# A change to a kernel

A Trainium2 kernel in raw Bass. Each change is traced through the code before it is run; then its result is given, and at the end why.

## The inputs

From the reference program:

~~~python
kernel_name = 'mk_xattn_ffn_d2_seqx_r8_9faff1'
~~~

The reference program's inputs, by name, type and shape:

~~~text
x: float32 [4, 256, 256]
ctx_512: float32 [4, 256, 64]
L0_xattn_Wq: float32 [64, 64]
L0_xattn_Wk: float32 [64, 64]
L0_xattn_gamma_raw: float32 []
L0_ffn_gate_w: float32 [1024, 256]
L0_ffn_up_w: float32 [1024, 256]
L0_ffn_down_w: float32 [256, 1024]
L1_xattn_Wq: float32 [2048, 256]
L1_xattn_w_kc_q: float32 [16, 128, 192]
L1_xattn_w_kc_kv: float32 [16, 128, 64]
L1_xattn_W_qr: float32 [16, 192, 64]
L1_xattn_W_kr: float32 [16, 64, 64]
L1_xattn_Wo: float32 [256, 2048]
L1_ffn_weight: float32 [256, 256]
L1_ffn_scale: float32 [256]
L1_ffn_expert_masks: float32 [32, 256, 256]
L1_ffn_router_w: float32 [32, 256]
~~~

## The kernel

This version passes the check below. Parts that the changes do not touch are left out, as marked.

~~~python
from contextlib import ExitStack
import numpy as np
import concourse.bass as bass
from concourse import mybir
P = 128
F32 = mybir.dt.float32
F16 = mybir.dt.float16
F8 = mybir.dt.float8e4
U32 = mybir.dt.uint32
ALU = mybir.AluOpType
ACT = mybir.ActivationFunctionType
AX_X = mybir.AxisListType.X
B, S, D = 4, 256, 256
T = S // P
C = D // P
DC = 64
TOPK = int(S * 0.3)
ROUNDS = (TOPK + 7) // 8
I = 1024
BLK = 32
H, HK, DQ, R = 16, 128, 192, 64
PAIRS = H // 2
J = 2 * DQ // P
E = 32
EC = 2
NEC = E // EC
EF = 4
EPS = 1e-5
FP8_MAX = 448.0
EXP_BITS = 0x7F800000
ROUND4 = 1.5 * 2.0 ** 20
MIN_NORMAL = 2.0 ** -6
ROUND_INT = 1.5 * 2.0 ** 23
class Count:
    def __init__(self, sem, per_batch, setup=0):
        self.sem, self.per_batch, self.setup = sem, per_batch, setup
    def at(self, b, k):
        return b * self.per_batch + self.setup + k
class Bank:
    def __init__(self, tensor, filled, drained):
        self.tensor, self.filled, self.drained, self.turn = tensor, filled, drained, {}
    def free(self, key):
        return self.turn[key]
    def done(self, key):
        return self.turn[key] + 1
def tensor_order():
    steps = [("adjacency", 0)]
    steps += [("fold_q", n) for n in range(H // 2)]
    steps += [("adjacency_turn", 0)]
    steps += [("fold_k", n) for n in range(2 * J)]
    steps += [("fold_o", n) for n in range(4)]
    steps += [("turn_w", m, n) for m in range(2) for n in range(4)]
    steps += [("ffn_in", 0)] + [("ffn_up", 0, u) for u in range(4)]
    steps += [("turn_w", 2, n) for n in range(4)]
    for t in range(T):
        steps += [("hidden_turn", 0, t), ("ffn_down", 0, t)]
    for b in range(B):
        more = b + 1 < B
        experts = experts_beside(b)
        steps += [("keys_turn", b), ("x_turn", b)]
        if b >= 2:
            steps += [("expert", b - 2, FILLS - 1)]
        steps += [("project_first", b, 0), ("project", b, 0)]
        if more:
            steps += [("adjacency", b + 1)]
        steps += [("to_keys", b, 0), ("project_first", b, 1), ("project", b, 1)]
        if b >= 1:
            steps += [("att_out", b - 1)]
        for p in range(PAIRS):
            first, second = BESIDE[min(b, 1)][p] if more else ([], [])
            steps += [("scores", b, p)]
            if p >= 1:
                steps += [("context", b, p - 1)]
            if p + 1 < PAIRS:
                steps += [("to_keys", b, p + 1)]
            if p + 2 < PAIRS:
                steps += [("project_first", b, p + 2)]
            steps += [("expert", b - 1, f) for f in experts[p][0]]
            if p + 2 < PAIRS:
                steps += [("project", b, p + 2)]
            if p == 0 and b >= 1:
                steps += [("moe_turn", b - 1)]
            steps += [(name, b + 1, *args) for name, *args in first]
            steps += [("expert", b - 1, f) for f in experts[p][1]]
            steps += [("attn_turn", b, p, 0)]
            if p == 0 and b >= 1:
                steps += [("logits", b - 1)]
            steps += [("expert", b - 1, f) for f in experts[p][2]]
            steps += [(name, b + 1, *args) for name, *args in second]
            steps += [("expert", b - 1, f) for f in experts[p][3]]
            steps += [("attn_turn", b, p, 1)]
        if b >= 1:
            steps += [("expert", b - 1, FILLS - 2)]
        steps += [("context", b, PAIRS - 1)]
    steps += [("expert", B - 2, FILLS - 1), ("att_out", B - 1), ("moe_turn", B - 1), ("logits", B - 1)]
    steps += [("expert", B - 1, f) for f in range(FILLS)]
    return steps
BESIDE = [{
    0: ([], []),
    1: ([], []),
    2: ([], [('adjacency_turn',)]),
    3: ([], []),
    4: ([('ffn_in',)], [('ffn_up', 0), ('ffn_up', 1)]),
    5: ([('ffn_up', 2)], [('ffn_up', 3)]),
    6: ([('hidden_turn', 0)], []),
    7: ([('ffn_down', 0), ('hidden_turn', 1)], [('ffn_down', 1)]),
# ... lines 107 to 116 left out
VECTOR_BESIDE = [{
# ... lines 118 to 135 left out
POOL_BESIDE = [{
# ... lines 137 to 154 left out
NORM_STEP = [3, 3]
EXPERTS_LAST = [
# ... lines 157 to 164 left out
EXPERTS = [
# ... lines 166 to 173 left out
def experts_beside(b):
    none = ([], [], [], [])
    if b == 0:
        return [none] * PAIRS
    return [none] + (EXPERTS_LAST if b == B - 1 else EXPERTS)
FILLS = T * E // EF
def banks_of(name, *args):
    if name == "fold_q":
        return [("S0", "S1"), ("GA", "UA")][args[0] % 2]
    if name == "fold_o":
        return [("QC", "S0")[args[0] % 2]]
    if name == "fold_k":
        return [("TP", "QC")[args[0] % 2]]
    if name == "attn_turn" and args[2] == 1 and args[1] < 4 and args[0] < B - 1:
        return ["UA"]
    if name == "project_first":
        return []
    if name == "turn_w":
        return [("GA", "UA")[args[1] % 2]]
    if name == "expert":
        return ("GA", "UA") if args[0] >= B - 2 and args[1] % T == 0 else ("S0", "S1")
    return {
        "adjacency": ["GA", "UA"], "adjacency_turn": ["GA"], "ffn_in": ["UA"], "ffn_up": ["GA", "UA"],
        "hidden_turn": ["GA", "UA"], "ffn_down": ["GA"], "keys_turn": ["TP"], "x_turn": ["TP"],
        "project": ["QB"], "to_keys": ["QC"], "scores": ["S0", "S1"], "attn_turn": ["TP"], "context": ["QB"],
        "att_out": ["QC"], "moe_turn": ["TP"], "logits": ["QC"],
    }[name]
def build(nc, x, ctx_nat, ctx_t, adj_wq, adj_wk, gamma, gate_w, up_w, down_w, att_wq, kc_q, kc_kv,
          qr_t, kr_t, wo_t, moe_w, moe_scale, moe_masks, router, cos_q, sin_q, cos_k, sin_k, ident,
          rank, out):
    ctx = ExitStack()
    with ctx:
        def sb(name, cols, dt=F32, parts=P):
            return ctx.enter_context(nc.sbuf_tensor(name, [parts, cols], dt))
        def count(name, per_batch, setup=0):
            return Count(ctx.enter_context(nc.semaphore(name)), per_batch, setup)
        def bank(name, cols):
            return Bank(ctx.enter_context(nc.psum_tensor(name, [P, cols], F32)),
                        ctx.enter_context(nc.semaphore(name + "_filled")),
                        ctx.enter_context(nc.semaphore(name + "_drained")))
        def v3(ap, n):
            return ap.rearrange("p (a b) -> p a b", a=n)
# ... lines 216 to 258 left out
        def part(cols):
            at[0] += cols
            return reg[:, at[0] - cols:at[0]]
# ... lines 262 to 269 left out
        cT = part(PAIRS * S)
# ... lines 271 to 283 left out
        ex, df, rk = (route[:, i * T * E:(i + 1) * T * E] for i in range(1, 4))
        raw_q = reg[:, 0:H * DQ]
        raw_qr = reg[:, 3072:3072 + H * DQ]
        raw_kv = reg[:, 6144:6144 + H * DC]
        raw_kr = reg[:, 7168:7168 + H * 2 * DC]
        raw_wq = wM[:, 0:H * D]
        raw_wo = wE[:, :].bitcast(F32)
        nat = [wU[:, :], wD[:, :], reg[:, 9216:11264]]
        wmag = [ffn[:, 0:2048], masks[:, :], reg[:, 3072:5120]]
        wA_full = [ffn[:, 2048:2816], ffn[:, 2816:3584]]
        wscale = [wsc[:, 0:64], wsc[:, 64:128]]
        QB = bank("qb", 1024)
        S0 = bank("s0", 512)
        S1 = bank("s1", 512)
        QC = bank("qc", 512)
        TP = bank("tp", 512)
        GA = bank("ga", 512)
        UA = bank("ua", 512)
        by_name = {"QB": QB, "S0": S0, "S1": S1, "QC": QC, "TP": TP, "GA": GA, "UA": UA}
        order = tensor_order()
        for step in order:
            for name in banks_of(*step):
                turns = by_name[name].turn
                turns[step] = len(turns)
        def bank_of(*step):
            return by_name[banks_of(*step)[0]]
        def both_banks(*step):
            return [by_name[name] for name in banks_of(*step)]
        ld_x, ld_cxt, ld_cxn = (count(n, 16) for n in ("ld_x", "ld_cxt", "ld_cxn"))
        ld_adj = count("ld_adj", 0, 16 * 4)
        ld_nat = [count(f"ld_nat{i}", 0, 16) for i in range(3)]
# ... lines 315 to 370 left out
        def ln_small(i):
            o = 24 * i
            st = small[:, o:o + 12].rearrange("p (t s) -> p t s", t=T)
            mv = small[:, o + 12:o + 16].rearrange("p (t s) -> p t s", t=T)
            return st, mv, small[:, o + 16:o + 18], small[:, o + 18:o + 20], small[:, o + 20:o + 22], small[:, o + 22:o + 24]
        @block.sync
        def _(sp):
            def load_a(b):
                sp.wait_ge(y2_ready.sem, y2_ready.at(b, 0))
                sp.dma_start(v3(xb[:, :], T), x[b].rearrange("(t p) d -> p t d", p=P)).then_inc(ld_x.sem, 16)
                if b >= 1:
                    sp.wait_ge(GA.filled, GA.done(("adjacency", b - 1)))
                sp.dma_start(cxt[:, :], ctx_t[b]).then_inc(ld_cxt.sem, 16)
            def load_b(b):
                if b == 0:
                    sp.wait_ge(UA.filled, UA.done(("fold_q", H // 2 - 1)))
                else:
                    sp.wait_ge(kv_ready.sem, kv_ready.at(b, 0))
                sp.dma_start(v3(cxn, T), ctx_nat[b].rearrange("(t p) d -> p t d", p=P)).then_inc(ld_cxn.sem, 16)
# ... lines 390 to 429 left out
        def _(pe):
            def mm(dst, lhsT, rhs, start=True, stop=True, check=True):
                return nc.tensor.matmul(dst, lhsT, rhs, start=start, stop=stop, skip_group_check=not check)
            def turn(dst, src):
                return nc.tensor.transpose(dst, src, idn[:, :])
            def fold_q(n):
                if n == 0:
                    pe.wait_ge(ld_fold_q.sem, 32)
                for c, k in enumerate(both_banks("fold_q", n)):
                    pe.wait_ge(k.drained, k.free(("fold_q", n)))
                    for hh in range(2):
                        h = 2 * n + hh
                        last = mm(k.tensor[:, hh * DQ:(hh + 1) * DQ],
                                  raw_wq[:, h * D + c * P:h * D + (c + 1) * P], raw_q[:, h * DQ:(h + 1) * DQ])
                    last.then_inc(k.filled, 1)
            def fold_k(n):
                j, half = divmod(n, 2)
                k = bank_of("fold_k", n)
                if n == 0:
                    pe.wait_ge(ld_fold_k.sem, 48)
                pe.wait_ge(k.drained, k.free(("fold_k", n)))
                for a in range(4):
                    o = k.tensor[:, a * P:(a + 1) * P]
# ... lines 453 to 457 left out
            def fold_o(n):
                k = bank_of("fold_o", n)
                if n == 0:
                    pe.wait_ge(ld_fold_o.sem, 32)
                pe.wait_ge(k.drained, k.free(("fold_o", n)))
                for pp in range(2):
                    for hh in range(2):
                        h = 4 * n + 2 * pp + hh
                        last = mm(k.tensor[hh * 64:(hh + 1) * 64, pp * D:(pp + 1) * D],
                                  raw_kv[:, h * DC:(h + 1) * DC], raw_wo[:, h * D:(h + 1) * D])
                last.then_inc(k.filled, 1)
            def turn_w(m, n):
                k = bank_of("turn_w", m, n)
                pe.wait_ge(w_ready.sem, m + 1)
                pe.wait_ge(k.drained, k.free(("turn_w", m, n)))
                for a in range(4):
                    if m < 2:
# ... lines 475 to 481 left out
            def adjacency(b):
                key = ("adjacency", b)
                if b == 0:
                    pe.wait_ge(ld_adj.sem, 64)
                pe.wait_ge(ld_cxt.sem, ld_cxt.at(b, 16))
                pe.wait_ge(GA.drained, GA.free(key))
                mm(GA.tensor[0:DC, 0:S], awq[:, :], cxt[:, :])
                mm(GA.tensor[0:DC, S:2 * S], awk[:, :], cxt[:, :]).then_inc(GA.filled, 1)
                pe.wait_ge(GA.drained, GA.done(key))
                pe.wait_ge(UA.drained, UA.free(key))
                for t in range(T):
                    last = mm(UA.tensor[:, t * S:(t + 1) * S], qk0[:, t * P:(t + 1) * P], qk0[:, S:2 * S])
                last.then_inc(UA.filled, 1)
            def adjacency_turn(b):
                pe.wait_ge(am_ready.sem, am_ready.at(b, T))
                pe.wait_ge(GA.drained, GA.free(("adjacency_turn", b)))
                for r in range(T):
                    for c in range(T):
                        last = turn(GA.tensor[:, r * S + c * P:r * S + (c + 1) * P], am[:, c * S + r * P:c * S + (r + 1) * P])
                last.then_inc(GA.filled, 1)
            def ffn_in(b):
                pe.wait_ge(hq_ready.sem, hq_ready.at(b, 1))
                pe.wait_ge(UA.drained, UA.free(("ffn_in", b)))
                for c in range(C):
                    for t in range(T):
                        last = turn(UA.tensor[:, c * S + t * P:c * S + (t + 1) * P], hq[:, t * D + c * P:t * D + (c + 1) * P])
                last.then_inc(UA.filled, 1)
            def ffn_up(b, u):
# ... lines 510 to 515 left out
                for k, w in ((GA, wG), (UA, wU)):
                    pe.wait_ge(k.drained, k.free(key))
                    for c in range(C):
                        last = mm(k.tensor[:, :], xqT[:, c * S + t * P:c * S + (t + 1) * P],
                                  w[:, c * I + half * 512:c * I + (half + 1) * 512], c == 0, c == C - 1)
                    last.then_inc(k.filled, 1)
            def hidden_turn(b, t):
                key = ("hidden_turn", b, t)
                pe.wait_ge(hq_ready.sem, hq_ready.at(b, 2 + t))
                for k, j0 in ((GA, 0), (UA, 4)):
                    pe.wait_ge(k.drained, k.free(key))
                    for j in range(4):
                        last = turn(k.tensor[:, j * P:(j + 1) * P], hq[:, (j0 + j) * P:(j0 + j + 1) * P])
                    last.then_inc(k.filled, 1)
            def ffn_down(b, t):
                pe.wait_ge(GA.drained, GA.free(("ffn_down", b, t)))
                if b == 0 and t == 0:
                    pe.wait_ge(UA.drained, UA.done(("turn_w", 2, 3)))
                pe.wait_ge(UA.drained, UA.done(("hidden_turn", b, t)))
                for j in range(I // P):
                    last = mm(GA.tensor[:, 0:D], hqT[:, j * P:(j + 1) * P], wD[:, j * D:(j + 1) * D], j == 0, j == I // P - 1)
                last.then_inc(GA.filled, 1)
            def keys_turn(b):
                kvn = kvns[b % 2]
                pe.wait_ge(kv_ready.sem, kv_ready.at(b, 1))
                pe.wait_ge(TP.drained, TP.free(("keys_turn", b)))
                for t in range(T):
                    last = turn(TP.tensor[:, t * P:(t + 1) * P], kvn[:, t * P:(t + 1) * P])
                last.then_inc(TP.filled, 1)
            def turn_x(key, ready):
                b = key[1]
                pe.wait_ge(ready.sem, ready.at(b, T))
                pe.wait_ge(TP.drained, TP.free(key))
                for c in range(C):
                    for t in range(T):
                        last = turn(TP.tensor[:, c * S + t * P:c * S + (t + 1) * P], xnat[:, t * D + c * P:t * D + (c + 1) * P])
                last.then_inc(TP.filled, 1)
            def x_turn(b):
                turn_x(("x_turn", b), xn3_ready)
            def moe_turn(b):
                turn_x(("moe_turn", b), xn4_ready)
            def project_tile(p, j, x_turned=None):
                parts = [(wx, xx, c) for wx, xx in ((wA_hi, xT_hi), (wA_lo, xT_hi), (wA_hi, xT_lo)) for c in range(C)]
                for i, (wx, xx, c) in enumerate(parts):
                    if x_turned is not None and i == 2 * C:
                        pe.wait_ge(TP.drained, TP.done(x_turned))
                    o = c * H * DQ + (J * p + j) * P
                    last = mm(QB.tensor[:, j * S:(j + 1) * S], wx[:, o:o + P], xx[:, c * S:(c + 1) * S],
                              i == 0, i == len(parts) - 1)
                return last
            def project_first(b, p):
                if p == 0:
                    pe.wait_ge(xT_hi_ready.sem, xT_hi_ready.at(b, 1))
                    if b == 0:
                        pe.wait_ge(wA_ready.sem, H // 2)
                pe.wait_ge(QB.drained, QB.free(("project", b, p)))
                project_tile(p, 0, ("x_turn", b) if p == 0 else None)
            def project(b, p):
                for j in range(1, J):
                    last = project_tile(p, j)
                last.then_inc(QB.filled, 1)
            def to_keys(b, p):
                pe.wait_ge(QB.drained, QB.done(("project", b, p)))
                pe.wait_ge(QC.drained, QC.free(("to_keys", b, p)))
                o = QC.tensor
                def w(g, j):
                    m0 = ((g * PAIRS + p) * J + j) * P
                    return wM[:, m0:m0 + P]
                def q(g, j):
                    return qcs[:, (g * J + j) * S:(g * J + j + 1) * S]
                mm(o[:, 0:S], w(0, 1), q(0, 1), True, False, check=False)
                mm(o[:, 0:S], w(1, 1), q(1, 1), False, False, check=False)
                for g in range(2):
                    mm(o[0:DC, 0:S], w(g, 0)[:, 0:DC], q(g, 0), False, False, check=False)
                    last = mm(o[DC:P, 0:S], w(g, 2)[:, DC:P], q(g, 2), False, g == 1, check=False)
                last.then_inc(QC.filled, 1)
            def scores(b, p):
                pe.wait_ge(QC.drained, QC.done(("to_keys", b, p)))
                for k in (S0, S1):
                    pe.wait_ge(k.drained, k.free(("scores", b, p)))
                for t in range(T):
                    for hh, k in enumerate((S0, S1)):
                        r = slice(hh * DC, (hh + 1) * DC)
                        last = mm(k.tensor[:, t * S:(t + 1) * S], qk[r, t * P:(t + 1) * P], key[r, :])
                        if t == T - 1:
                            last.then_inc(k.filled, 1)
            def attn_turn(b, p, hh):
                pe.wait_ge(attn_ready.sem, attn_ready.at(b, 2 * p + hh + 1))
                k = bank_of("attn_turn", b, p, hh)
                pe.wait_ge(k.drained, k.free(("attn_turn", b, p, hh)))
                for c in range(T):
                    for t in range(T):
                        last = turn(k.tensor[:, c * S + t * P:c * S + (t + 1) * P],
                                    attn[p % 2][:, (2 * hh + t) * S + c * P:(2 * hh + t) * S + (c + 1) * P])
                last.then_inc(k.filled, 1)
            def context(b, p):
                kvn = kvns[b % 2]
                for hh in range(2):
                    k = bank_of("attn_turn", b, p, hh)
                    pe.wait_ge(k.drained, k.done(("attn_turn", b, p, hh)))
                pe.wait_ge(QB.drained, QB.free(("context", b, p)))
                for hh in range(2):
                    for c in range(T):
                        last = mm(QB.tensor[DC * hh:DC * (hh + 1), 0:S], kvn[:, c * 2 * DC:c * 2 * DC + DC],
                                  attT[:, (2 * hh + c) * S:(2 * hh + c + 1) * S], c == 0, c == T - 1)
                last.then_inc(QB.filled, 1)
            def att_out(b):
                pe.wait_ge(QB.drained, QB.done(("context", b, PAIRS - 1)))
                pe.wait_ge(QC.drained, QC.free(("att_out", b)))
                for t in range(T):
                    for p in range(PAIRS):
                        last = mm(QC.tensor[:, t * D:(t + 1) * D], cT[:, p * S + t * P:p * S + (t + 1) * P],
                                  wF[:, p * D:(p + 1) * D], p == 0, p == PAIRS - 1)
                last.then_inc(QC.filled, 1)
            def logits(b):
                pe.wait_ge(TP.drained, TP.done(("moe_turn", b)))
                pe.wait_ge(QC.drained, QC.free(("logits", b)))
                for t in range(T):
                    for c in range(C):
                        last = mm(QC.tensor[:, t * E:(t + 1) * E], x4T[:, c * S + t * P:c * S + (t + 1) * P],
                                  rtr[:, c * E:(c + 1) * E], c == 0, c == C - 1)
                last.then_inc(QC.filled, 1)
            def expert(b, f):
                q, t = divmod(f, T)
                if f == 0:
                    pe.wait_ge(mask_used.sem, NEC)
                    pe.wait_ge(xhi_ready.sem, xhi_ready.at(b, 1))
                    pe.wait_ge(xlo_ready.sem, xlo_ready.at(b, 1))
                for half, k in enumerate(both_banks("expert", b, f)):
                    e = EF * q + 2 * half
                    pe.wait_ge(k.drained, k.free(("expert", b, f)))
                    for c in range(C):
                        for i, src in enumerate((xhi, xlo)):
                            last = mm(k.tensor[:, :], src[:, c * S + t * P:c * S + (t + 1) * P],
                                      wE[:, (c * E + e) * D:(c * E + e + 2) * D], c == 0 and i == 0, c == C - 1 and i == 1)
                    last.then_inc(k.filled, 1)
# ... lines 652 to 657 left out
        def _(act):
            def drain(bank, key, dst, src):
                act.wait_ge(bank.filled, bank.done(key))
                nc.scalar.copy(dst, src).then_inc(bank.drained, 1)
            def fold_q(n):
                w = 2 * DQ
                if n >= 2:
                    act.wait_ge(wA_ready.sem, n - 1)
                for c, k in enumerate(both_banks("fold_q", n)):
                    act.wait_ge(k.filled, k.done(("fold_q", n)))
                    nc.scalar.copy(wA_full[n % 2][:, c * w:(c + 1) * w], k.tensor[:, 0:w]).then_inc(wA_copy.sem, 1)
                    nc.scalar.copy(v3(wA_hi[:, :], C)[:, c, n * w:(n + 1) * w], k.tensor[:, 0:w]).then_inc(k.drained, 1)
            def fold_k(n):
                j, half = divmod(n, 2)
                k = bank_of("fold_k", n)
                act.wait_ge(k.filled, k.done(("fold_k", n)))
                src = k.tensor[:, :].rearrange("p (a g d) -> p g a d", a=4, g=2)
                dst = wM[:, :].rearrange("p (g a j m) -> p g a j m", g=2, a=PAIRS, j=J)[:, :, 4 * half:4 * half + 4, j, :]
                for lo, hi, col in {0: ((0, P, 0),), 1: ((0, 64, 0), (64, P, DC)), 2: ((0, P, DC),)}[j]:
                    for g in range(2):
                        last = nc.scalar.copy(dst[lo:hi, g, :, col:col + DC], src[lo:hi, g])
                last.then_inc(k.drained, 1)
            def fold_o(n):
                k = bank_of("fold_o", n)
                drain(k, ("fold_o", n), wF[:, n * 512:(n + 1) * 512], k.tensor[:, 0:512])
            def turn_w(m, n):
                k = bank_of("turn_w", m, n)
                drain(k, ("turn_w", m, n), (wG, wU, wD)[m][:, n * 512:(n + 1) * 512], k.tensor[:, :])
            def norm(b, i, dst, src, ready):
                _, _, r, nb, a1, b1 = ln_small(i)
                scale, bias = (a1, b1) if i == 0 else (r, nb)
                act.wait_ge(ln_ready[i].sem, ln_ready[i].at(b, ln_ready[i].per_batch))
                for t in range(T):
                    nc.scalar.activation(dst[:, t * D:(t + 1) * D], src[:, t * D:(t + 1) * D], ACT.Identity,
                                         bias=bias[:, t:t + 1], scale=scale[:, t:t + 1]).then_inc(ready.sem, 1)
            def adjacency(b):
                drain(GA, ("adjacency", b), qk0[:, :], GA.tensor[0:DC, :])
            def adjacency_tanh(b):
                act.wait_ge(UA.drained, UA.done(("adjacency", b)))
                nc.scalar.activation(th[:, :], sim[:, :], ACT.Tanh, scale=1.0 / 32).then_inc(th_ready.sem, 1)
            def ffn_in(b):
                drain(UA, ("ffn_in", b), xqT, UA.tensor[:, :])
            def ffn_up(b, u):
                act.wait_ge(GA.filled, GA.done(("ffn_up", b, u)))
                act.wait_ge(UA.drained, UA.free(("ffn_up", b, u)))
                nc.scalar.activation(sg[:, :], GA.tensor[:, :], ACT.Tanh, scale=0.5).then_inc(thg_ready.sem, 1)
            def hidden_turn(b, t):
                drain(GA, ("hidden_turn", b, t), hqT[:, 0:512], GA.tensor[:, :])
                drain(UA, ("hidden_turn", b, t), hqT[:, 512:1024], UA.tensor[:, :])
            def keys_turn(b):
                drain(TP, ("keys_turn", b), key, TP.tensor[:, 0:S])
            def x_turn(b):
                act.wait_ge(TP.filled, TP.done(("x_turn", b)))
                nc.scalar.copy(xT_hi, TP.tensor[:, :]).then_inc(xT_hi_ready.sem, 1)
            def to_keys(b, p):
                drain(QC, ("to_keys", b, p), qk, QC.tensor[:, 0:S])
            def attn_turn(b, p, hh):
                k = bank_of("attn_turn", b, p, hh)
                drain(k, ("attn_turn", b, p, hh), attT[:, hh * 512:(hh + 1) * 512], k.tensor[:, :])
            def softmax(b, p):
                for k in range(4):
                    s = (S0, S1)[k // 2]
                    if k % 2 == 0:
                        act.wait_ge(nmax_ready.sem, nmax_ready.at(b, 2 * p + k // 2 + 1))
                    o = 4 * (p % 2) + k
                    nc.scalar.activation(attn[p % 2][:, k * S:(k + 1) * S], s.tensor[:, (k % 2) * S:(k % 2 + 1) * S], ACT.Exp,
                                         bias=nmax[:, o:o + 1], accum_out=ssum[:, o:o + 1])\
                        .then_inc(exp_done.sem if k % 2 == 0 else s.drained, 1)
            def context(b, p):
                if b >= 1:
                    act.wait_ge(QC.filled, QC.done(("att_out", b - 1)))
                drain(QB, ("context", b, p), cT[:, p * S:(p + 1) * S], QB.tensor[:, 0:S])
            def moe_turn(b):
                if b == 0:
                    act.wait_ge(mask_used.sem, NEC)
                drain(TP, ("moe_turn", b), x4T, TP.tensor[:, :])
                act.wait_ge(TP.drained, TP.done(("moe_turn", b)))
                nc.scalar.copy(xhi[:, :], x4T).then_inc(xhi_ready.sem, 1)
            def route_exp(b):
                act.wait_ge(rt_step.sem, rt_step.at(b, 2))
                nc.scalar.activation(ex, df, ACT.Exp).then_inc(ex_done.sem, 1)
            def expert(b, m):
                key = ("expert", b, T * m)
                if m == 0:
                    act.wait_ge(rt_step.sem, rt_step.at(b, 7))
                    if b >= 1:
                        act.wait_ge(stored.sem, stored.at(b, 0))
                for half, k in enumerate(both_banks(*key)):
                    n = 2 * m + half
                    act.wait_ge(k.filled, k.done(key))
                    if n > 0 and summed.at(b, max(n - 2, 0)) > 0:
                        act.wait_ge(summed.sem, summed.at(b, max(n - 2, 0)))
                    for i in range(2):
                        e = EF * m + 2 * half + i
                        dst = acc[:, 0, i] if n == 0 else scaled[half][:, i * D:(i + 1) * D]
                        ins = nc.scalar.activation(dst, k.tensor[:, i * D:(i + 1) * D], ACT.Copy, scale=selw[:, 0, e:e + 1])
                    ins.then_inc(k.drained, 1)
            def moe_norm(b):
                act.wait_ge(QC.drained, QC.done(("att_out", b)))
                norm(b, 3, xnat, x3, xn4_ready)
            act.wait_ge(ld_adj.sem, 64)
# ... lines 759 to 778 left out
                turn_w(2, n)
            for t in range(T):
                hidden_turn(0, t)
            for b in range(B):
                more = b + 1 < B
                keys_turn(b)
                norm(b, 2, xnat, x2[b % 2], xn3_ready)
                if b >= 2:
                    expert(b - 2, FILLS // T - 1)
                x_turn(b)
                if more:
                    adjacency(b + 1)
                to_keys(b, 0)
                if more:
                    adjacency_tanh(b + 1)
                    norm(b + 1, 0, y2, xb, y2_ready)
                experts = experts_beside(b)
                def experts_of(fills):
                    for f in fills:
                        if f % T == 0:
                            expert(b - 1, f // T)
                beside = {"ffn_in": ffn_in, "ffn_up": ffn_up, "hidden_turn": hidden_turn}
                for p in range(PAIRS):
                    first, second = BESIDE[min(b, 1)][p] if more else ([], [])
                    if p >= 1:
                        context(b, p - 1)
                    softmax(b, p)
                    if p == 0 and b >= 1:
                        moe_norm(b - 1)
                    if p + 1 < PAIRS:
                        to_keys(b, p + 1)
                    if p == NORM_STEP[min(b, 1)] and more:
                        norm(b + 1, 1, xn, x1, xn_ready)
                    if p == 0 and b >= 1:
                        moe_turn(b - 1)
                    experts_of(experts[p][0])
                    for name, *args in first:
                        if name in beside:
                            beside[name](b + 1, *args)
                    experts_of(experts[p][1])
                    attn_turn(b, p, 0)
                    experts_of(experts[p][2])
                    for name, *args in second:
                        if name in beside:
                            beside[name](b + 1, *args)
                    experts_of(experts[p][3])
                    attn_turn(b, p, 1)
                    if p == 0 and b >= 1:
                        route_exp(b - 1)
                context(b, PAIRS - 1)
            expert(B - 2, FILLS // T - 1)
            moe_norm(B - 1)
            moe_turn(B - 1)
            route_exp(B - 1)
            for m in range(FILLS // T):
                expert(B - 1, m)
        @block.vector
        def _(dve):
            def quantise(step, q0, free, f0, src, dst, mag, scale, blocks, part=None):
                def blk(ap):
                    return v3(ap, blocks)
                if part != 1:
# ... lines 841 to 843 left out
                    if f0 > 0:
                        dve.wait_ge(free.sem, f0)
                    nc.vector.tensor_scalar(scale, amax[:, 0:blocks], 1.0 / FP8_MAX, 1e-30,
                                            ALU.mult, ALU.max).then_inc(step.sem, 1)
# ... lines 848 to 860 left out
            def round_off(b, n, dst, mag):
                dve.wait_ge(q_step.sem, q_step.at(b, 8 * n + 7))
                nc.vector.tensor_tensor(dst, dst, mag, ALU.subtract).then_inc(q_step.sem, 1)
            def quantise_w(m):
                if m == 2:
                    dve.wait_ge(QC.filled, QC.done(("fold_k", 2 * J - 1)))
                quantise(w_step, w0[m], w_ready, m - 1, nat[m], nat[m], wmag[m], wscale[m % 2], 64)
                if m == 1:
                    dve.wait_ge(w_step.sem, w0[m] + 7)
                    nc.vector.tensor_tensor(nat[m], nat[m], wmag[m], ALU.subtract).then_inc(w_step.sem, 1)
            def quantise_in(b):
                quantise(q_step, q_step.at(b, 0), hq_ready, hq_ready.at(b, 0), xn, qy[:, 0:512], qm[:, 0:512], qsc[:, 0:16], 16)
                round_off(b, 0, qy[:, 0:512], qm[:, 0:512])
            def quantise_hidden(b, t, part=None):
                n = 1 + t
                quantise(q_step, q_step.at(b, 8 * n), hq_ready, hq_ready.at(b, n), hid, qy, qm, qsc[:, 0:32], 32, part)
                if part != 0:
                    round_off(b, n, qy, qm)
            def stats(b, i, src):
                st, mv = ln_small(i)[:2]
                for t in range(T):
                    nc.vector.bn_stats(st[:, t, :], src[:, t * D:(t + 1) * D]).then_inc(ln_stats[i].sem, 1)
                for t in range(T):
                    dve.wait_ge(ln_stats[i].sem, ln_stats[i].at(b, t + 1))
                    nc.vector.bn_aggr(mv[:, t, :], st[:, t, :]).then_inc(ln_mv[i].sem, 1)
            def adjacency(b):
                dve.wait_ge(UA.filled, UA.done(("adjacency", b)))
                nc.vector.tensor_copy(sim[:, :], UA.tensor[:, :]).then_inc(UA.drained, 1)
                dve.wait_ge(ld_x.sem, ld_x.at(b, 16))
                stats(b, 0, xb)
# ... lines 891 to 906 left out
            def masked(b):
                dve.wait_ge(th1_ready.sem, th1_ready.at(b, 1))
                for t in range(T):
                    thr = top[:, t * 8 + (TOPK - 1) % 8:t * 8 + (TOPK - 1) % 8 + 1]
                    dve.wait_ge(topk_step.sem, topk_step.at(b, len(topk) - T + 1 + t))
                    nc.vector.scalar_tensor_tensor(am[:, t * S:(t + 1) * S], sim[:, t * S:(t + 1) * S], thr,
                                                   th[:, t * S:(t + 1) * S], ALU.is_ge, ALU.mult).then_inc(am_ready.sem, 1)
            def adjacency_out(b):
                key = ("adjacency_turn", b)
                dve.wait_ge(am_ready.sem, am_ready.at(b, T))
                dve.wait_ge(GA.filled, GA.done(key))
                nc.vector.tensor_tensor(am[:, :], am[:, :], GA.tensor[:, :], ALU.add).then_inc(GA.drained, 1)
                dve.wait_ge(GA.drained, GA.done(key))
                dve.wait_ge(y2_ready.sem, y2_ready.at(b, T))
                dve.wait_ge(gam_ready.sem, 2)
                nc.vector.scalar_tensor_tensor(x1[:, :], am[:, :], gam[:, 3:4], y2[:, :], ALU.mult, ALU.add).then_inc(x1_ready.sem, 1)
                dve.wait_ge(x1_ready.sem, x1_ready.at(b, 1))
                stats(b, 1, x1)
            def ffn_in(b):
                dve.wait_ge(xn_ready.sem, xn_ready.at(b, T))
                if b == 0:
                    dve.wait_ge(w_ready.sem, 1)
                quantise_in(b)
# ... lines 930 to 942 left out
            def ffn_down(b, t):
                dve.wait_ge(GA.filled, GA.done(("ffn_down", b, t)))
                if b >= 2:
                    dve.wait_ge(QC.drained, QC.done(("att_out", b - 2)))
                nc.vector.tensor_tensor(x2[b % 2][:, t * D:(t + 1) * D], x1[:, t * D:(t + 1) * D], GA.tensor[:, 0:D],
                                        ALU.add).then_inc(GA.drained, 1)
                if t == T - 1:
                    dve.wait_ge(GA.drained, GA.done(("ffn_down", b, t)))
                    stats(b, 2, x2[b % 2])
            def low(dst, src, hi):
                return nc.vector.tensor_tensor(dst, src, hi, ALU.subtract)
            def x_turn(b):
                dve.wait_ge(xT_hi_ready.sem, xT_hi_ready.at(b, 1))
                low(xT_lo, TP.tensor[:, :], xT_hi).then_inc(TP.drained, 1)
            def rotate(b, p):
                key = ("project", b, p)
                if p == 0:
                    dve.wait_ge(ld_tab.sem, 112)
                dve.wait_ge(QB.filled, QB.done(key))
                if p >= 1:
                    dve.wait_ge(QC.filled, QC.done(("to_keys", b, p - 1)))
                for g, tab in enumerate((cosq, sinq)):
                    nc.vector.tensor_tensor(qcs[:, g * J * S:(g + 1) * J * S], QB.tensor[:, 0:J * S], tab[:, :],
                                            ALU.mult).then_inc(qc_ready.sem if g == 0 else QB.drained, 1)
            def row_max(b, p):
                for hh, k in enumerate((S0, S1)):
                    o = 4 * (p % 2) + 2 * hh
                    dve.wait_ge(k.filled, k.done(("scores", b, p)))
                    nc.vector.tensor_reduce(nmax[:, o:o + 2], v3(k.tensor[:, :], T), AX_X, ALU.max,
                                            negate=True).then_inc(nmax_ready.sem, 1)
            def row_sum(b, p):
                o = 4 * (p % 2)
                dve.wait_ge(S0.drained, S0.done(("scores", b, p)))
                dve.wait_ge(S1.drained, S1.done(("scores", b, p)))
                nc.vector.reciprocal(rsum[:, o:o + 4], ssum[:, o:o + 4]).then_inc(rsum_ready.sem, 1)
            def att_out(b):
                dve.wait_ge(QC.filled, QC.done(("att_out", b)))
                dve.wait_ge(o_ready.sem, o_ready.at(b, 0))
                nc.vector.tensor_tensor(x3, x2[b % 2][:, :], QC.tensor[:, :], ALU.add).then_inc(QC.drained, 1)
                dve.wait_ge(QC.drained, QC.done(("att_out", b)))
                stats(b, 3, x3)
# ... lines 984 to 986 left out
                def wide(s):
                    return s.unsqueeze(2).to_broadcast([P, T, E])
# ... lines 989 to 1009 left out
            def expert(b, m):
                t = T - 1
                key = ("expert", b, T * m + t)
                if m == 0:
                    dve.wait_ge(rt_step.sem, rt_step.at(b, 7))
                    dve.wait_ge(stored.sem, stored.at(b, 0))
                banks = both_banks(*key)
                for i in range(EF):
                    e, chain, k = EF * m + i, i % 2, banks[i // 2]
                    src, w = k.tensor[:, chain * D:(chain + 1) * D], selw[:, t, e:e + 1]
                    if chain == 0:
                        dve.wait_ge(k.filled, k.done(key))
                    if i == 2:
                        dve.wait_ge(acc_step.sem, acc_step.at(b, 2 * m + 1))
                    elif i == 3:
                        dve.wait_ge(banks[0].drained, banks[0].done(key))
                    elif m > 0 and i == 0:
                        dve.wait_ge(acc_step.sem, acc_step.at(b, 2 * m))
                    elif m > 0:
                        before = ("expert", b, T * (m - 1) + t)
                        dve.wait_ge(banks[1].drained, banks[1].done(before))
                    if m == 0 and i < 2:
                        ins = nc.vector.tensor_scalar(acc[:, t, chain], src, w, None, ALU.mult)
                    else:
                        ins = nc.vector.scalar_tensor_tensor(acc[:, t, chain], src, w, acc[:, t, chain], ALU.mult, ALU.add)
                    ins.then_inc(acc_step.sem if chain == 0 else k.drained, 1)
# ... lines 1036 to 1073 left out
                def experts_of(fills):
                    for f in fills:
                        if f % T == 1:
                            expert(b - 1, f // T)
# ... lines 1078 to 1080 left out
                    def first_stream(gap):
                        for name, *args in VECTOR_BESIDE[min(b, 1)][p][gap] if more else []:
                            steps[name](b + 1, *args)
# ... lines 1084 to 1112 left out
        def _(pool):
            def ts(dst, src, s1, s2, o1, o2=None):
                if o2 is None:
                    return nc.gpsimd.tensor_scalar(dst, src, s1, None, o1)
                return nc.gpsimd.tensor_scalar(dst, src, s1, s2, o1, o2)
            def dequant(ready, src, dst, scale, blocks):
                nc.gpsimd.tensor_tensor(v3(dst, blocks), v3(src, blocks),
                                        scale.unsqueeze(2).to_broadcast([P, blocks, BLK]), ALU.mult).then_inc(ready.sem, 1)
            def dequant_w(m):
                pool.wait_ge(w_step.sem, w0[m + 1])
                if m != 1:
                    nc.gpsimd.tensor_tensor(nat[m], nat[m], wmag[m], ALU.subtract).then_inc(w_rounded.sem, 1)
                    pool.wait_ge(w_rounded.sem, 1 + m // 2)
                dequant(w_ready, nat[m], nat[m], wscale[m % 2], 64)
# ... lines 1127 to 1143 left out
            def adjacency(b):
                pool.wait_ge(th_ready.sem, th_ready.at(b, 1))
                ts(th[:, :], th[:, :], 1.0, None, ALU.add).then_inc(th1_ready.sem, 1)
                rstd(b, 0)
            def ffn_in(b):
                if b >= 1:
                    pool.wait_ge(UA.filled, UA.done(("hidden_turn", b - 1, 1)))
                pool.wait_ge(q_step.sem, q_step.at(b, 8))
                dequant(hq_ready, qy[:, 0:512], hq[:, 0:512], qsc[:, 0:16], 16)
            def ffn_up(b, t):
                pool.wait_ge(UA.filled, UA.done(("ffn_in", b) if t == 0 else ("hidden_turn", b, 0)))
                pool.wait_ge(q_step.sem, q_step.at(b, 8 * (2 + t)))
                dequant(hq_ready, qy, hq, qsc[:, 0:32], 32)
            def keys(b):
                pool.wait_ge(ld_cxn.sem, ld_cxn.at(b, 16))
                pool.wait_ge(ld_tab.sem, 112)
                if b == 0:
                    pool.wait_ge(UA.filled, UA.done(("turn_w", 2, 3)))
                hw = DC // 2
                a, r = v3(kvtmp[:, 0:T * DC], T), v3(kvtmp[:, T * DC:2 * T * DC], T)
                c3, cs, sn = v3(cxn, T), v3(cosk[:, :], T), v3(sink[:, :], T)
                nc.gpsimd.tensor_tensor(a, c3, cs, ALU.mult).then_inc(kv_step.sem, 1)
                nc.gpsimd.tensor_tensor(r[:, :, 0:hw], c3[:, :, hw:DC], sn[:, :, 0:hw], ALU.mult).then_inc(kv_step.sem, 1)
                nc.gpsimd.tensor_tensor(r[:, :, hw:DC], c3[:, :, 0:hw], sn[:, :, hw:DC], ALU.mult).then_inc(kv_step.sem, 1)
                pool.wait_ge(kv_step.sem, kv_step.at(b, 3))
                if b >= 2:
                    pool.wait_ge(QB.filled, QB.done(("context", b - 2, PAIRS - 1)))
                k4 = kvns[b % 2].rearrange("p (t u d) -> p t u d", t=T, u=2)
                nc.gpsimd.tensor_tensor(k4[:, :, 0, :], a, r, ALU.add).then_inc(kv_step.sem, 1)
                nc.gpsimd.tensor_tensor(k4[:, :, 1, :], a, r, ALU.add).then_inc(kv_ready.sem, 1)
            def attention(b, p):
                o = 4 * (p % 2)
                pool.wait_ge(rsum_ready.sem, rsum_ready.at(b, p + 1))
                for hh in range(2):
                    a = v3(attn[p % 2], 4)[:, 2 * hh:2 * hh + 2]
                    nc.gpsimd.tensor_tensor(a, a, rsum[:, o + 2 * hh:o + 2 * hh + 2].unsqueeze(2).to_broadcast([P, 2, S]),
                                            ALU.mult).then_inc(attn_ready.sem, 1)
            def result(b):
                tiles = T if b < B - 1 else 1
# ... lines 1183 to 1195 left out
            def expert(b, m):
                key = ("expert", b, T * m)
                for half, k in enumerate(both_banks(*key)):
                    n = 2 * m + half
                    pool.wait_ge(k.drained, k.done(key))
                    if n > 1:
                        pool.wait_ge(summed.sem, summed.at(b, n - 1))
                    if n > 0:
                        nc.gpsimd.tensor_tensor(acc_rows[:, 0:2 * D], acc_rows[:, 0:2 * D], scaled[half], ALU.add)\
                            .then_inc(summed.sem, 1)
            def experts_of(b, fills):
                for f in fills:
                    if f % T == 0:
                        expert(b - 1, f // T)
            def expert_weights(n):
                we = wE[:, :].rearrange("p (c e o) -> p c e o", c=C, e=E)
                src = masks[:, (n % 2) * 1024:(n % 2 + 1) * 1024].rearrange("p (c e o) -> p c e o", c=C, e=EC)
                if n == 0:
                    pool.wait_ge(tern_step.sem, 3)
                    pool.wait_ge(S0.filled, S0.done(("fold_o", 3)))
                pool.wait_ge(ld_mask[n % 2].sem, 16 * (n // 2 + 1))
                for c in range(C):
                    last = nc.gpsimd.tensor_tensor(we[:, c, n * EC:(n + 1) * EC, :], src[:, c],
                                                   tern[:, c * D:(c + 1) * D].unsqueeze(1).to_broadcast([P, EC, D]),
                                                   ALU.mult, saturate=False)
                last.then_inc(mask_used.sem, 1)
# ... lines 1222 to 1280 left out
    def rope(length, dim):
        inv = (1.0 / 10000.0 ** (np.arange(0, dim, 2, dtype=np.float32) / np.float32(dim))).astype(np.float32)
        f = np.arange(length, dtype=np.float32)[:, None] * inv[None, :]
        return np.repeat(np.sin(f), 2, axis=-1).astype(np.float32), np.repeat(np.cos(f), 2, axis=-1).astype(np.float32)
# ... lines 1285 to 1296 left out
    def a(name):
        return np.asarray(i[name])
# ... lines 1299 to 1318 left out
_INS = ["x", "ctx_nat", "ctx_t", "adj_wq", "adj_wk", "gamma", "gate_w", "up_w", "down_w", "att_wq", "kc_q", "kc_kv",
        "qr_t", "kr_t", "wo_t", "moe_w", "moe_scale", "moe_masks", "router", "cos_q", "sin_q", "cos_k", "sin_k",
        "ident", "rank"]
def kernel(**inputs):
# ... lines 1323 to 1326 left out
    arrays, args = {}, []
    for name in _INS:
        arrays[f"in_{name}"] = laid[name]
        args.append(nc.dram_tensor(f"in_{name}", laid[name].shape, mybir.dt.from_np(laid[name].dtype),
                                   kind="ExternalInput").ap())
    out = nc.dram_tensor("out_0", (B, S, D), F32, kind="ExternalOutput").ap()
# ... lines 1333 to 1336 left out
~~~

## The check

Each version is built for the chip and then run in the instruction-level simulator with its race detector on. The run must end, and the outputs must be finite and agree with the reference within bounds. A version can fail by a data race, a semaphore race, a deadlock, NaN or inf, wrong values, a read of memory that it has not written, or a refusal by the build. The simulator fills memory that was never written with NaN and refuses most reads of bytes that still belong to an earlier tile.

## Change 1, to the kernel above

~~~diff
--- before.py
+++ after.py
@@ -63,16 +63,28 @@
         steps += [("project_first", b, 0), ("project", b, 0)]
         if more:
             steps += [("adjacency", b + 1)]
-        steps += [("to_keys", b, 0), ("project_first", b, 1), ("project", b, 1)]
+        if b >= 1:
+            steps += [("attn_turn", b - 1, PAIRS - 1, 0)]
+        steps += [("to_keys", b, 0)]
+        if b >= 1:
+            steps += [("attn_turn", b - 1, PAIRS - 1, 1)]
+        steps += [("project_first", b, 1)]
+        if b >= 1:
+            steps += [("context", b - 1, PAIRS - 1)]
+        steps += [("project", b, 1)]
         if b >= 1:
             steps += [("att_out", b - 1)]
         for p in range(PAIRS):
             first, second = BESIDE[min(b, 1)][p] if more else ([], [])
+            if p >= 1:
+                steps += [("attn_turn", b, p - 1, 0)]
             steps += [("scores", b, p)]
             if p >= 1:
-                steps += [("context", b, p - 1)]
+                steps += [("attn_turn", b, p - 1, 1)]
             if p + 1 < PAIRS:
                 steps += [("to_keys", b, p + 1)]
+            if p >= 1:
+                steps += [("context", b, p - 1)]
             if p + 2 < PAIRS:
                 steps += [("project_first", b, p + 2)]
             steps += [("expert", b - 1, f) for f in experts[p][0]]
@@ -82,16 +94,14 @@
                 steps += [("moe_turn", b - 1)]
             steps += [(name, b + 1, *args) for name, *args in first]
             steps += [("expert", b - 1, f) for f in experts[p][1]]
-            steps += [("attn_turn", b, p, 0)]
             if p == 0 and b >= 1:
                 steps += [("logits", b - 1)]
             steps += [("expert", b - 1, f) for f in experts[p][2]]
             steps += [(name, b + 1, *args) for name, *args in second]
             steps += [("expert", b - 1, f) for f in experts[p][3]]
-            steps += [("attn_turn", b, p, 1)]
         if b >= 1:
             steps += [("expert", b - 1, FILLS - 2)]
-        steps += [("context", b, PAIRS - 1)]
+    steps += [("attn_turn", B - 1, PAIRS - 1, 0), ("attn_turn", B - 1, PAIRS - 1, 1), ("context", B - 1, PAIRS - 1)]
     steps += [("expert", B - 2, FILLS - 1), ("att_out", B - 1), ("moe_turn", B - 1), ("logits", B - 1)]
     steps += [("expert", B - 1, f) for f in range(FILLS)]
     return steps
@@ -184,8 +194,6 @@
         return [("QC", "S0")[args[0] % 2]]
     if name == "fold_k":
         return [("TP", "QC")[args[0] % 2]]
-    if name == "attn_turn" and args[2] == 1 and args[1] < 4 and args[0] < B - 1:
-        return ["UA"]
     if name == "project_first":
         return []
     if name == "turn_w":
@@ -195,7 +203,7 @@
     return {
         "adjacency": ["GA", "UA"], "adjacency_turn": ["GA"], "ffn_in": ["UA"], "ffn_up": ["GA", "UA"],
         "hidden_turn": ["GA", "UA"], "ffn_down": ["GA"], "keys_turn": ["TP"], "x_turn": ["TP"],
-        "project": ["QB"], "to_keys": ["QC"], "scores": ["S0", "S1"], "attn_turn": ["TP"], "context": ["QB"],
+        "project": ["QB"], "to_keys": ["QC"], "scores": ["S0", "S1"], "attn_turn": ["TP"], "context": ["CX"],
         "att_out": ["QC"], "moe_turn": ["TP"], "logits": ["QC"],
     }[name]
 def build(nc, x, ctx_nat, ctx_t, adj_wq, adj_wk, gamma, gate_w, up_w, down_w, att_wq, kc_q, kc_kv,
@@ -293,13 +301,15 @@
         wA_full = [ffn[:, 2048:2816], ffn[:, 2816:3584]]
         wscale = [wsc[:, 0:64], wsc[:, 64:128]]
         QB = bank("qb", 1024)
+        CX = Bank(QB.tensor[:, J * S:(J + 1) * S], ctx.enter_context(nc.semaphore("cx_filled")),
+                  ctx.enter_context(nc.semaphore("cx_drained")))
         S0 = bank("s0", 512)
         S1 = bank("s1", 512)
         QC = bank("qc", 512)
         TP = bank("tp", 512)
         GA = bank("ga", 512)
         UA = bank("ua", 512)
-        by_name = {"QB": QB, "S0": S0, "S1": S1, "QC": QC, "TP": TP, "GA": GA, "UA": UA}
+        by_name = {"QB": QB, "CX": CX, "S0": S0, "S1": S1, "QC": QC, "TP": TP, "GA": GA, "UA": UA}
         order = tensor_order()
         for step in order:
             for name in banks_of(*step):
@@ -613,14 +623,14 @@
                 for hh in range(2):
                     k = bank_of("attn_turn", b, p, hh)
                     pe.wait_ge(k.drained, k.done(("attn_turn", b, p, hh)))
-                pe.wait_ge(QB.drained, QB.free(("context", b, p)))
+                pe.wait_ge(CX.drained, CX.free(("context", b, p)))
                 for hh in range(2):
                     for c in range(T):
-                        last = mm(QB.tensor[DC * hh:DC * (hh + 1), 0:S], kvn[:, c * 2 * DC:c * 2 * DC + DC],
+                        last = mm(CX.tensor[DC * hh:DC * (hh + 1), :], kvn[:, c * 2 * DC:c * 2 * DC + DC],
                                   attT[:, (2 * hh + c) * S:(2 * hh + c + 1) * S], c == 0, c == T - 1)
-                last.then_inc(QB.filled, 1)
+                last.then_inc(CX.filled, 1)
             def att_out(b):
-                pe.wait_ge(QB.drained, QB.done(("context", b, PAIRS - 1)))
+                pe.wait_ge(CX.drained, CX.done(("context", b, PAIRS - 1)))
                 pe.wait_ge(QC.drained, QC.free(("att_out", b)))
                 for t in range(T):
                     for p in range(PAIRS):
@@ -726,7 +736,7 @@
             def context(b, p):
                 if b >= 1:
                     act.wait_ge(QC.filled, QC.done(("att_out", b - 1)))
-                drain(QB, ("context", b, p), cT[:, p * S:(p + 1) * S], QB.tensor[:, 0:S])
+                drain(CX, ("context", b, p), cT[:, p * S:(p + 1) * S], CX.tensor)
             def moe_turn(b):
                 if b == 0:
                     act.wait_ge(mask_used.sem, NEC)
@@ -788,7 +798,12 @@
                 x_turn(b)
                 if more:
                     adjacency(b + 1)
+                if b >= 1:
+                    attn_turn(b - 1, PAIRS - 1, 0)
                 to_keys(b, 0)
+                if b >= 1:
+                    attn_turn(b - 1, PAIRS - 1, 1)
+                    context(b - 1, PAIRS - 1)
                 if more:
                     adjacency_tanh(b + 1)
                     norm(b + 1, 0, y2, xb, y2_ready)
@@ -801,12 +816,15 @@
                 for p in range(PAIRS):
                     first, second = BESIDE[min(b, 1)][p] if more else ([], [])
                     if p >= 1:
-                        context(b, p - 1)
+                        attn_turn(b, p - 1, 0)
+                        attn_turn(b, p - 1, 1)
                     softmax(b, p)
                     if p == 0 and b >= 1:
                         moe_norm(b - 1)
                     if p + 1 < PAIRS:
                         to_keys(b, p + 1)
+                    if p >= 1:
+                        context(b, p - 1)
                     if p == NORM_STEP[min(b, 1)] and more:
                         norm(b + 1, 1, xn, x1, xn_ready)
                     if p == 0 and b >= 1:
@@ -816,16 +834,16 @@
                         if name in beside:
                             beside[name](b + 1, *args)
                     experts_of(experts[p][1])
-                    attn_turn(b, p, 0)
                     experts_of(experts[p][2])
                     for name, *args in second:
                         if name in beside:
                             beside[name](b + 1, *args)
                     experts_of(experts[p][3])
-                    attn_turn(b, p, 1)
                     if p == 0 and b >= 1:
                         route_exp(b - 1)
-                context(b, PAIRS - 1)
+            for hh in range(2):
+                attn_turn(B - 1, PAIRS - 1, hh)
+            context(B - 1, PAIRS - 1)
             expert(B - 2, FILLS // T - 1)
             moe_norm(B - 1)
             moe_turn(B - 1)
@@ -1167,7 +1185,7 @@
                 nc.gpsimd.tensor_tensor(r[:, :, hw:DC], c3[:, :, 0:hw], sn[:, :, hw:DC], ALU.mult).then_inc(kv_step.sem, 1)
                 pool.wait_ge(kv_step.sem, kv_step.at(b, 3))
                 if b >= 2:
-                    pool.wait_ge(QB.filled, QB.done(("context", b - 2, PAIRS - 1)))
+                    pool.wait_ge(CX.filled, CX.done(("context", b - 2, PAIRS - 1)))
                 k4 = kvns[b % 2].rearrange("p (t u d) -> p t u d", t=T, u=2)
                 nc.gpsimd.tensor_tensor(k4[:, :, 0, :], a, r, ALU.add).then_inc(kv_step.sem, 1)
                 nc.gpsimd.tensor_tensor(k4[:, :, 1, :], a, r, ALU.add).then_inc(kv_ready.sem, 1)
~~~

### Trace

1. Hunks in order.
- `tensor_order`: `attn_turn(b,p,*)` moves from iteration p to around `scores(b,p+1)`. `context(b,p-1)` goes after `to_keys(b,p+1)`. Pair 7 of a batch spills into the next batch's head, and for the last batch after the loop.
- `banks_of`: `attn_turn` always uses TP, and `context` uses a new name CX.
- Banks: CX is `QB.tensor[:, J * S:(J + 1) * S]` with its own semaphores `cx_filled` and `cx_drained`.
- PE: `context`'s wait and outputs, and `att_out`'s wait for the last context, go to CX.
- ACT `context`: drains CX. The ACT program order is moved to match.
- Pool `keys`: waits on `CX.filled` instead of `QB.filled`.

2. Shapes. J = 2*192/128 = 3 and S = 256, so CX is columns 768..1023 of a 1024-column fp32 tensor. That is 4096 bytes per partition, two 2 KiB banks. Bank 0 holds columns 0..511 (project tiles j=0 and j=1). Bank 1 holds columns 512..1023: tile j=2 at 512..767 and CX at 768..1023. The bytes are disjoint and in bounds, but CX shares a physical bank with tile j=2.

3. Counters. Are QB's turns still consistent? Only `project` now counts on QB, and `rotate` increments `QB.drained` once per project. CX counts one fill by PE and one drain by ACT per context. For `context(0,0)`, `free` is 0; for `context(0,1)` it is 1. Each CX semaphore has one incrementing engine, so no wait can be met by a different increment. Closed by `turns[step] = len(turns)`.

4. Does PE block on something that ACT has not reached? For p=1, PE runs `attn_turn(b,0,0)`, `scores(b,1)`, `attn_turn(b,0,1)`, `to_keys(b,2)`, `context(b,0)`. ACT runs attn 0, attn 1, `softmax(b,1)`, `to_keys(b,2)`, `context(b,0)`. The scores need `QC.done(to_keys(b,1))`, drained in ACT iteration 0, and S0/S1 drained by earlier work. The second turn needs TP drained by ACT's first. No cycle appears in these printed lines.

5. Batch edge, b=1. PE runs keys_turn, x_turn, project 0, `adjacency(2)`, `attn_turn(0,7,0)`, `to_keys(1,0)`, `attn_turn(0,7,1)`, `project_first(1,1)`, `context(0,7)`, `project(1,1)`, `att_out(0)`. ACT runs x_turn, adjacency, attn 0, to_keys, attn 1, context. The orders agree. At the end, b=3, both engines place pair 7 before `expert(B - 2, FILLS - 1)` on PE and before `expert(B - 2, FILLS // T - 1)` on ACT. Part of the DVE loop is left out; its unseen order is not guessed at.

6. SBUF reuse. Is `attT` overwritten too early? ACT writes it for pair p in iteration p+1, after its own `context(b,p-1)` drain in iteration p, which waited for PE's fill. `attn[p % 2]`: `softmax(b,p)` follows both drains of pair p-1, later than the PE reads of pair p-2. `qk`: `to_keys(b,p+1)` is filled on PE after `scores(b,p)`. Matmuls complete in order, as the Trainium skill's tensor engine page states. These close.

7. `kvns` and `cT`. `context(b-1,7)` now runs in batch b and reads `kvns[(b-1)%2]`; `keys(b+1)` overwrites that buffer. The Pool wait for `context(b-2,7)`, shifted by one batch, covers it through `CX.filled`. `cT` slice 7 is written before `att_out(b-1)`, which waits on `CX.drained`. Slice 0 of batch b waits on `QC.done(("att_out", b - 1))`. Closed.

8. PE writes and the written bits. Context groups are complete before another group opens in bank 1: `c == T - 1` ends each one, and PE is in order. A later `start` by tile j=2 clears bits over the bank but not data, as the Trainium skill's PSUM page says, so CX values survive. Finite values are expected.

9. Does the context write meet a `rotate` read of bank 1? For p=1, `context(b,0)` follows `to_keys(b,2)`, which waits for `QB.done(("project", b, 2))`. Both rotate reads of project 2 are over, and project 3 has not begun. At the edge, `project_first(1,1)` waits for project 0's drain before `context(0,7)`. Ordered.

10. The converse: does ACT's drain of CX finish before PE writes tile j=2 of the next project? After `context(b,0)`, PE issues `project_first(b,3)`, waiting only on `QB.drained` at `QB.free(("project", b, 3))`, which was met by rotate of project 2. Then `project(b,3)` runs `for j in range(1, J)`; j=2 writes columns 512..767 in bank 1 with no wait on `CX.drained`. ACT's `drain(CX, ...)` starts at `CX.filled` and reads bank 1 on all partitions. The next PE wait on `CX.drained` is in `context(b,1)`, one iteration later.

11. Does another edge imply that order? PE's waits between the two are on QB and, at most, on expert banks. Expert lists are partly left out, but batch 0 has none: `experts_beside(0)` returns empty lists. With b=0 and p=1, `experts[p][0]` is empty and the `BESIDE` steps come only after `project(b, p + 2)`, so PE goes from `context(0,0)` straight to `project_first(0,3)` and `project(0,3)`. Nothing there follows the ACT drain. Before the change, context sat in QB and `project_first` waited on `QB.drained`, which included the context drain; that edge went with the move.

12. A second pair: DVE `rotate(0,3)` reads columns 0..767, bank 1 included, after `QB.filled`, also without a wait for the ACT drain. The last batch's final context has no following project and is clean.

13. How much slack is there? Tiles j=0 and j=1, twelve matmuls, separate the context from j=2, so overlap in time may not occur. Nothing enforces it, however. The PSUM page says that two engines on the same bank and quadrant collide even at disjoint columns, and asks for guarding by bank. Slack is not an order.

14. Weighing. The order and the SBUF hazards close, and values would be right if no collision is raised. The fault met first is the unordered pair of the ACT read of CX and the PE write of tile j=2 in the same bank, from `context(0,0)` with `project(0,3)`. It is missing on every schedule as an order, though only possible as an overlap in time. The forecast is a race report for a PSUM bank conflict; a detector that compares bytes only would let it pass.

Verdict before the run: it fails with a data race (chance of passing: 37 in 100).

### Result

The version failed with a data race.

~~~text
PsumBankConflict: PSUM bank conflict (core 0): Activation READ(qb) and the earlier PE WRITE(qb) both use PSUM bank 1, partitions 0-31, and nothing orders them: the earlier instruction is PE instruction #308 and engine Activation is only synchronized with PE instructions through #290.
Prior Instruction I-561 :  PE Matmult out=[dt.float32@qb_set+512:[[1024, 128], [1, 256]]] in=[dt.float16@reg_set+2560:[[22528, 128], [1, 256]], dt.float16@wA_hi_set+4480:[[6144, 128], [1, 128]]] start_tensor_calc=False stop_tensor_calc=True tile_size=(128, 128) tile_position=(0, 0)  update:S[qb_filled]++1
Current Instruction I-3368 : ACT TensorCopy wait:S[cx_filled]>=1 out=[dt.float32@reg_set+6272:[[11264, 128], [1, 256]]] in=[dt.float32@qb_set+768:[[1024, 128], [1, 256]]]  update:S[cx_drained]++1
~~~

## Trying a fix

Steps 10 and 11 found it. PE #308, eighteen matmuls after #290, is the last matmul of tile j=2 in `project(0, 3)`, writing `qb` from column 512; `cx_filled` >= 1 orders ACT only through `context(0, 0)`. That tile must wait for every earlier CX drain, edges included.

~~~diff
--- before.py
+++ after.py
@@ -582,5 +582,8 @@
                 project_tile(p, 0, ("x_turn", b) if p == 0 else None)
             def project(b, p):
+                contexts = sum(s[0] == "context" for s in order[:order.index(("project", b, p))])
                 for j in range(1, J):
+                    if j == J - 1:
+                        pe.wait_ge(CX.drained, contexts)
                     last = project_tile(p, j)
                 last.then_inc(QB.filled, 1)
~~~

The count covers every context issued before the project, so tile j=2 follows each ACT read of bank 1, and `rotate` follows through `QB.filled`. Tiles j=0 and j=1 stay free to run early. The new wait reaches ACT's `softmax(b, p)`, hence `row_max(b, p)`; if the left-out DVE order puts `rotate(b, p + 2)` first, it deadlocks. The printed PE and ACT orders agree, and a likely natural DVE order leaves the odds good. Chance of passing: 80 in 100.

The patched version passed the check.

The run confirms the missing edge: with the wait before tile j=2 the check passes, though the patched version was not run on a chip. It cures the fault and keeps `CX` and the moved order. It gives up the overlap of that tile, and of the PE work queued behind it, with an ACT drain of a context issued before it. The deadlock that the forecast guessed at in the left-out DVE lines did not occur.

## Why change 1 failed

The rule is on the Trainium skill's PSUM page: accesses by two engines to one bank and quadrant must be kept apart, even at disjoint columns. In the passing kernel the context's QB turn did that, since `QB.free(("project", b, p))` included its drain.

A real overlap raises PSUM_COLLISION and spoils data, so a run on a chip can return wrong data; whether these two overlap in time there was not tested.

The trace in hindsight. Steps 10 and 11 decided it, and both hold. Step 12's second pair, `rotate(0,3)` against the ACT drain, was not what the run reported; in the patched version it is ordered too, because `rotate` waits for the fill by the tile that now follows the drain. Step 13's doubt is settled for the checker: slack was not accepted as an order, and between two engines in PSUM it works by bank and quadrant, not by bytes. Real overlap on a chip stays open. Step 5 set the left-out DVE order aside, and the fault did not need it.

To carry over. When a PSUM region is split off a tensor and given its own semaphores, check whether it shares a 2 KiB bank and a 32-partition quadrant with what stays, and whether the old counter was the only thing ordering the two engines there.
